# A change to a kernel

A Trainium2 kernel in raw Bass. Each change is traced through the code before it is run; then its result is given, and at the end why.

## The inputs

From the reference program:

~~~python
kernel_name = 'mk_perceiver_d2_seqx_r8_4d8f72'
~~~

The reference program's inputs, by name, type and shape:

~~~text
x: float32 [32, 64, 128]
ctx_1024: float32 [32, 128, 128]
mask_Bx1xSxS2_ik1: int32 [32, 1, 64, 128]
L0_xattn_WQ: float32 [128, 1024]
L0_xattn_WK: float32 [128, 1024]
L0_xattn_WV: float32 [128, 1024]
L0_xattn_WO: float32 [1024, 128]
L0_xattn_bO: float32 [128]
L0_attn_scale1: float32 [128]
L0_attn_scale2: float32 [128]
L0_attn_gamma: float32 [128]
L0_attn_qkv_w: float32 [384, 128]
L0_attn_proj_w: float32 [128, 128]
L0_attn_proj_b: float32 [128]
L0_attn_conv1_w: float32 [256, 128]
L0_attn_conv1_b: float32 [256]
L0_attn_conv2_w: float32 [128, 256]
L0_attn_conv2_b: float32 [128]
L0_ffn_router_w: float32 [128, 4]
L0_ffn_router_b: float32 [4]
L0_ffn_wq: float32 [4, 128, 128]
L0_ffn_bq: float32 [4, 128]
L0_ffn_wk: float32 [4, 128, 128]
L0_ffn_bk: float32 [4, 128]
L0_ffn_wv: float32 [4, 128, 128]
L0_ffn_bv: float32 [4, 128]
L0_ffn_wo: float32 [4, 128, 128]
L0_ffn_bo: float32 [4, 128]
L1_xattn_W_out: float32 [128, 128]
L1_xattn_b_out: float32 [128]
L1_attn_Wq: float32 [128, 128]
L1_attn_bq: float32 [128]
L1_attn_Wk: float32 [128, 128]
L1_attn_bk: float32 [128]
L1_attn_Wv: float32 [128, 128]
L1_attn_bv: float32 [128]
L1_attn_Wo: float32 [128, 128]
L1_attn_bo: float32 [128]
L1_attn_rel_emb: float32 [511, 8]
L1_ffn_ln1_weight: float32 [128]
L1_ffn_ln1_bias: float32 [128]
L1_ffn_ln2_weight: float32 [128]
L1_ffn_ln2_bias: float32 [128]
L1_ffn_qkv_weight: float32 [256, 128]
L1_ffn_proj_weight: float32 [128, 128]
L1_ffn_router_weight: float32 [128, 8]
L1_ffn_moe_w1: float32 [8, 128, 512]
L1_ffn_moe_w2: float32 [8, 512, 128]
~~~

## The kernel

This version passes the check below. Parts that the changes do not touch are left out, as marked.

~~~python
from contextlib import ExitStack
import concourse.bass as bass
from concourse import mybir
from concourse.alu_op_type import AluOpType as ALU
ACT = mybir.ActivationFunctionType
AX = mybir.AxisListType
F32 = mybir.dt.float32
BF16 = mybir.dt.bfloat16
I32 = mybir.dt.int32
U32 = mybir.dt.uint32
B, S, D = 32, 64, 128
KEYS = 128
# ... lines 13 to 15 left out
P = 128
TILES = B * S // P
# ... lines 18 to 23 left out
E1, TOPK, FFN = 8, 2, 512
# ... lines 25 to 28 left out
PACK = [("ident", 128), ("WQT", 1024), ("WKT", 1024), ("WVT", 1024), ("WO", 1024),
# ... lines 30 to 41 left out
WCOLS = _at
# ... lines 43 to 74 left out
def wait(eng, sem, value):
# ... lines 76 to 78 left out
    else:
        assert value.min_val > 0, "a wait in a loop has to be on a count above zero"
    eng.wait_ge(sem, value)
class Chain:
    def __init__(self, sem):
        self.sem, self.n = sem, 0
    def link(self, eng, ins):
        ins.then_inc(self.sem, 1)
        self.n += 1
        eng.wait_ge(self.sem, self.n)
def bc(ap, shape):
    return ap.broadcast_to(shape)
def build(nc, A, out):
    es = ExitStack()
    with es:
        def sb(name, shape, dt=F32):
            return es.enter_context(nc.sbuf_tensor(name, shape, dt))
        held = []
        def sems(st, prefix, names):
            got = {x: nc.alloc_semaphore(prefix + x) for x in names.split()}
            held.extend(got.values())
            return got
        def clear_semaphores():
            nc.clear_and_free_semaphores(held)
            nc.all_engine_barrier()
            held.clear()
        W = sb("W", [P, WCOLS])
        R = sb("R", [P, RCOLS])
        X = sb("X", [P, TILES, D])
        XnT = sb("XnT", [D, TILES * P])
        nhalf = sb("nhalf", [P, TILES])
        early = es.enter_context(ExitStack())
        ctx = early.enter_context(nc.sbuf_tensor("ctx", [KEYS, B, D], F32))
        ctxT = early.enter_context(nc.sbuf_tensor("ctxT", [D, B, KEYS], F32))
        def w(name, lo=0, n=None):
            o, width = OFF[name]
            return W[:, o + lo:o + (lo + n if n is not None else width)]
        def row(name, lo=0, n=None):
            o, width = ROFF[name]
            return R[:, o + lo:o + (lo + n if n is not None else width)]
        ident = w("ident")
        psS = [es.enter_context(nc.psum_tensor(f"scores{i}", [P, UCOL], F32)) for i in range(2)]
        psT = es.enter_context(nc.psum_tensor("probsT", [P, UCOL], F32))
        psO = es.enter_context(nc.psum_tensor("mixed", [P, 512], F32))
        psM = es.enter_context(nc.psum_tensor("misc", [P, 512], F32))
        def dram(name, shape, dt=F32):
            return nc.dram_tensor(name, shape, dt, kind="Internal").ap()
        shared = dict(nc=nc, A=A, out=out, es=es, early=early, sb=sb, sems=sems, W=W, R=R, X=X, XnT=XnT, ctx=ctx, ctxT=ctxT, nhalf=nhalf, w=w, row=row,
                     ident=ident, psS=psS, psT=psT, psO=psO, psM=psM, dram=dram)
        K = type("K", (), shared)
        load(K)
        stages = [stage_cross_wide, stage_linear, stage_mlp, stage_expert_attention, stage_cross_masked,
                  stage_relative, stage_causal, stage_moe]
        for f in stages:
            f(K)
            if f is stage_cross_masked:
                early.close()
            if f in (stage_mlp, stage_relative):
                clear_semaphores()
def load(K):
    nc = K.nc
    K.load = K.sems(K.es, "load_", "x weights first rest const")
    s = K.load
    with nc.Block() as block:
        @block.sync
        def _(sp):
            sp.dma_start(K.X[:, :, :], K.A["x"].rearrange("t p d -> p t d")).then_inc(s["x"], 16)
            sp.dma_start(K.W[:, 0:P], K.A["wpack"][:, 0:P]).then_inc(s["x"], 16)
            sp.dma_start(K.W[:, P:EARLY], K.A["wpack"][:, P:EARLY]).then_inc(s["weights"], 16)
            sp.dma_start(K.ctxT[:, :, :], K.A["ctxT"].rearrange("b d k -> d b k")).then_inc(s["first"], 16)
            sp.dma_start(K.ctx[:, :, :], K.A["ctx"].rearrange("b k d -> k b d")).then_inc(s["first"], 16)
            sp.dma_start(K.R[:, :], K.A["rpack"].partition_broadcast(P)).then_inc(s["first"], 16)
            sp.dma_start(K.W[:, EARLY:], K.A["wpack"][:, EARLY:]).then_inc(s["rest"], 16)
            sp.wait_ge(s["x"], 32)
        @block.gpsimd
        def _(pool):
            pool.memset(K.nhalf[:, :], -0.5).then_inc(s["const"], 1)
            pool.wait_ge(s["const"], 1)
def norm_stats(dve, stats, st6, mv, src, groups, var_ready):
    for t in range(TILES):
        last = dve.bn_stats(st6[:, t, :], src[:, t, :])
    last.then_inc(stats, 1)
    dve.wait_ge(stats, 1)
    for t in range(TILES):
# ... lines 163 to 168 stand in the diff
    groups = TILES // G
    src = K.X if src is None else src
    with ExitStack() as st:
        s = K.sems(st, tag, "stats scaled var vareps rstd normed turned copied logits logitsout xT")
        sb = lambda n, sh: st.enter_context(nc.sbuf_tensor(tag + n, sh, F32))
        st6, mv, rstd = sb("st6", [P, TILES, 6]), sb("mv", [P, TILES, 2]), sb("rstd", [P, TILES])
        xn = sb("xn", [P, TILES, D]) if keep is None else keep
        xT = sb("xT", [P, 2, G * P])
        with nc.Block() as block:
            @block.vector
            def _(dve):
                def logits(g):
                    dve.wait_ge(s["logits"], g + 1)
                    dve.tensor_copy(router[2][:, g * G:(g + 1) * G, :],
                                    K.psO[:, 0:G * router[1]].rearrange("p (g e) -> p g e", g=G)).then_inc(s["logitsout"], 1)
                norm_stats(dve, s["stats"], st6, mv, src, groups, s["var"])
                for g in range(groups):
                    dve.wait_ge(s["rstd"], g + 1)
                    for t in range(g * G, (g + 1) * G):
                        last = dve.tensor_scalar(xn[:, t, :], src[:, t, :], mv[:, t, 0:1], rstd[:, t:t + 1],
                                                 ALU.subtract, ALU.mult)
                    if affine is not None:
                        rows = xn[:, g * G:(g + 1) * G, :]
                        for i, (op, v) in enumerate(((ALU.mult, affine[0]), (ALU.add, affine[1]))):
                            last.then_inc(s["scaled"], 1)
                            dve.wait_ge(s["scaled"], 2 * g + i + 1)
                            last = dve.tensor_tensor(rows, rows, bc(K.row(v).unsqueeze(1), [P, G, D]), op)
                    last.then_inc(s["normed"], 1)
                    if router is not None and g:
                        logits(g - 1)
                if router is not None:
# ... lines 200 to 205 stand in the diff
                    for i in range(G):
                        last = pe.transpose(K.psS[g % 2][:, i * P:(i + 1) * P], xn[:, g * G + i, :], K.ident)
                    last.then_inc(s["turned"], 1)
                    if router is not None:
                        pe.wait_ge(s["xT"], g + 1)
                        wait(pe, s["logitsout"], g)
                        for i in range(G):
# ... lines 213 to 218 stand in the diff
                    act.wait_ge(s["turned"], g + 1)
                    if router is not None:
                        wait(act, s["logits"], g - 1)
                        act.copy(xT[:, g % 2, :], K.psS[g % 2][:, 0:G * P]).then_inc(s["xT"], 1)
                    act.copy(K.XnT[:, g * G * P:(g + 1) * G * P], K.psS[g % 2][:, 0:G * P]).then_inc(s["copied"], 1)
            @block.gpsimd
            def _(pool):
                for g in range(groups):
                    tiles = slice(g * G, (g + 1) * G)
                    pool.wait_ge(s["var"], g + 1)
                    pool.tensor_scalar(rstd[:, tiles], mv[:, tiles, 1], LN_EPS, None, ALU.add).then_inc(s["vareps"], 1)
                    pool.wait_ge(s["vareps"], g + 1)
                    pool.tensor_tensor(rstd[:, tiles], rstd[:, tiles], K.nhalf[:, tiles], ALU.pow).then_inc(s["rstd"], 1)
UNIT_SEMS = "scored maxed shifted exped turned tcopied mixed recip normed "
class Attention:
    def __init__(self, K, st, s, tag, total, keys, scale, cols=UCOL):
        self.K, self.s, self.total, self.keys, self.scale, self.cols = K, s, total, keys, scale, cols
        self.groups = cols // keys
        nc = K.nc
        self.P = st.enter_context(nc.sbuf_tensor(tag + "P", [P, 2, cols], F32))
        self.PT = st.enter_context(nc.sbuf_tensor(tag + "PT", [P, 2, cols], F32))
        self.mx = st.enter_context(nc.sbuf_tensor(tag + "mx", [P, 2, self.groups], F32))
        self.banks = (cols + 511) // 512
    def scores_free(self, pe, a):
        wait(pe, self.s["shifted" if self.bias is None else "biased"], a.n - 1)
    def shift(self, dve, a):
        if not a.inside(self.total):
            return
        s, g = self.s, self.groups
        sc = self.K.psS[a.up][:, 0:self.cols].rearrange("p (g k) -> p g k", g=g)
        pr = self.P[:, a.up, :].rearrange("p (g k) -> p g k", g=g)
        mx = self.mx[:, a.up, :]
        top = bc(mx.unsqueeze(2), [P, g, self.keys])
        dve.wait_ge(s["scored"], a.n + 1)
        if self.bias is not None:
            wait(dve, s["turned"], (a.n - 1) * self.banks)
            self.bias(dve, a, pr, sc).then_inc(s["biased"], 1)
            dve.wait_ge(s["biased"], a.n + 1)
            sc = pr
        wait(dve, s["shifted"], a.n - 1)
        dve.tensor_reduce(mx, sc, AX.X, ALU.max).then_inc(s["maxed"], 1)
        if self.bias is None:
            wait(dve, s["turned"], (a.n - 1) * self.banks)
        dve.wait_ge(s["maxed"], a.n + 1)
        dve.tensor_tensor(pr, sc, top, ALU.subtract).then_inc(s["shifted"], 1)
    def exp(self, act, a):
        if not a.inside(self.total):
            return
        act.wait_ge(self.s["shifted"], a.n + 1)
        act.activation(self.P[:, a.up, :], self.P[:, a.up, :], ACT.Exp, scale=self.scale).then_inc(self.s["exped"], 1)
    def turn(self, pe, a):
        if not a.inside(self.total):
            return
        pe.wait_ge(self.s["exped"], a.n + 1)
        for b in range(self.banks):
            wait(pe, self.s["tcopied"], (a.n - 1) * self.banks + b + 1)
            for c in range(4):
                i = 4 * b + c
                last = pe.transpose(self.K.psT[:, i * P:(i + 1) * P], self.P[:, a.up, i * P:(i + 1) * P], self.K.ident)
            last.then_inc(self.s["turned"], 1)
    def tcopy(self, act, a):
        if not a.inside(self.total):
            return
        for b in range(self.banks):
            act.wait_ge(self.s["turned"], a.n * self.banks + b + 1)
            wait(act, self.s[self.reader[0]], (a.n - 1) * self.reader[1])
            act.copy(self.PT[:, a.up, b * 512:(b + 1) * 512], self.K.psT[:, b * 512:(b + 1) * 512]).then_inc(
                self.s["tcopied"], 1)
    bias = None
    reader = "mixed", 1
def stage_cross_wide(K):
    layer_norm(K, "n1_")
    nc, w = K.nc, K.w
    with ExitStack() as st:
        s = K.sems(st, "c1_", UNIT_SEMS + "chain cin pre preout gt gtout read rtout scaled y yout xin")
        sb = lambda n, sh, dt=F32: st.enter_context(nc.sbuf_tensor("c1_" + n, sh, dt))
        AQ = sb("AQ", [P, HEADS, D])
        VO = sb("VO", [P, HEADS, D])
        xs = sb("xs", [P, 2, P])
        GT = sb("GT", [P, 2, TB, HEADS, S])
# ... lines 299 to 304 left out
        M = K.psM
        at.reader = "read", 2
        ahead = [K.psM, K.psO]
# ... lines 308 to 477 left out
def bank_views(K):
    return [K.psS[0][:, 0:512], K.psS[0][:, 512:1024], K.psS[1][:, 0:512], K.psS[1][:, 512:1024],
            K.psT[:, 0:512], K.psT[:, 512:1024], K.psO[:, :], K.psM[:, :]]
def stage_linear(K):
# ... lines 482 to 484 left out
    K.Xmid = K.early.enter_context(nc.sbuf_tensor("Xmid", [P, TILES, D], F32))
    with ExitStack() as st:
# ... lines 487 to 501 left out
        with nc.Block() as block:
# ... lines 503 to 654 left out
            def _(pe):
                def turn(a):
# ... lines 657 to 660 left out
                    for i in range(G):
                        last = pe.transpose(pT[:, i * P:(i + 1) * P], xn[:, a.par, i, :], K.ident)
# ... lines 663 to 672 left out
                def oturn(a):
# ... lines 674 to 677 left out
                    for i in range(G):
                        last = pe.transpose(pO[:, i * P:(i + 1) * P], o[:, a.par, i, :], K.ident)
# ... lines 680 to 722 left out
def stage_mlp(K):
# ... lines 724 to 726 left out
    with ExitStack() as st:
# ... lines 728 to 736 left out
        with nc.Block() as block:
# ... lines 738 to 822 left out
            def _(pe):
                def turn(a):
# ... lines 825 to 828 left out
                    for i in range(G):
                        last = pe.transpose(pT[a.par][:, i * P:(i + 1) * P], xn[:, a.par, i, :], K.ident)
# ... lines 831 to 839 left out
                def down(a):
                    if not inside(a):
                        return
                    pe.wait_ge(s["gelu"], 2 * (a.n + 1))
                    wait(pe, s["ya"], a.n - 1)
                    for i in range(G):
                        for c in range(2):
                            last = pe.matmul(pY[a.par][:, i * D:(i + 1) * D], hT[:, a.par, c, i * P:(i + 1) * P],
                                             w("conv2T", c * P, P), start=(c == 0), stop=(c == 1))
                    last.then_inc(s["y"], 1)
                def step(a):
                    down(a.plus(-1))
                    up(a)
                    turn(a.plus(1))
                pe.wait_ge(s["weights"], 1)
                turn(At(0, 0, 1))
                run_units(pe, 1, GROUPS, step, 1)
def rank_columns(dve, ch, rank, less, l, E):
    ch.link(dve, dve.memset(less[:, :, :, :], 0.0))
    shape = [P, TILES, E]
    for e in range(E):
        le = l[:, :, e:e + 1]
        if e + 1 < E:
            last = dve.tensor_tensor(less[:, :, e + 1:, e], l[:, :, e + 1:], bc(le, [P, TILES, E - e - 1]), ALU.is_le)
        if e:
            last = dve.tensor_tensor(less[:, :, 0:e, e], l[:, :, 0:e], bc(le, [P, TILES, e]), ALU.is_lt)
    ch.link(dve, last)
    ch.link(dve, dve.tensor_reduce(rank, less[:, :, :, :], AX.X, ALU.add))
def stage_expert_attention(K):
    nc, w, row = K.nc, K.w, K.row
    K.late = K.sems(K.es, "late_", "context")
    K.mask = K.early.enter_context(nc.sbuf_tensor("mask", [P, TILES, KEYS], I32))
    K.ctxS = K.early.enter_context(nc.sbuf_tensor("ctxS", [P, TILES, 2, KEYS], F32))
    with ExitStack() as keep:
        rt = lambda n, sh, dt=F32: keep.enter_context(nc.sbuf_tensor("e3_" + n, sh, dt))
        logits = rt("logits", [P, TILES, E0])
        layer_norm(K, "n3_", router=(w("rw"), E0, logits))
        wtok = rt("wtok", [P, TILES, E0])
        neg, batch = rt("neg", [P, TILES * E0, S], BF16), rt("batch", [P, P], BF16)
        Vbd = rt("Vbd", [P, 2, E0, PAIRS, TB, 2, HD + 1])
        bvb = rt("bvb", [P, E0, P])
        with ExitStack() as st:
            s = K.sems(st, "r3_", "chain shifted exped negated turned copied stored row cleared zeroed batch biases")
            sb = lambda n, sh, dt=F32: st.enter_context(nc.sbuf_tensor("r3_" + n, sh, dt))
            mx, ex, rank = sb("mx", [P, TILES]), sb("ex", [P, TILES, E0]), sb("rank", [P, TILES, E0])
            less, negm = sb("less", [P, TILES, E0, E0]), sb("negm", [P, TILES * E0])
            negT = sb("negT", [TILES * E0, P], BF16)
            scratch = K.dram("hbm_negT", (TB, TILES * E0, S), BF16)
            with nc.Block() as block:
                @block.vector
                def _(dve):
                    ch = Chain(s["chain"])
                    ch.link(dve, dve.tensor_tensor(logits[:, :, :], logits[:, :, :],
                                                   bc(row("rb").unsqueeze(1), [P, TILES, E0]), ALU.add))
                    ch.link(dve, dve.tensor_reduce(mx[:, :], logits[:, :, :], AX.X, ALU.max))
                    dve.tensor_tensor(ex[:, :, :], logits[:, :, :], bc(mx[:, :].unsqueeze(2), [P, TILES, E0]),
                                      ALU.subtract).then_inc(s["shifted"], 1)
                    rank_columns(dve, ch, rank[:, :, :], less, logits, E0)
                    ch.link(dve, dve.tensor_scalar(rank[:, :, :], rank[:, :, :], float(TOPK), None, ALU.is_lt))
                    dve.tensor_scalar(negm[:, :], rank[:, :, :].rearrange("p t e -> p (t e)"), 1.0, -NEG0, ALU.subtract,
                                      ALU.mult).then_inc(s["negated"], 1)
                    dve.wait_ge(s["exped"], 1)
                    ch.link(dve, dve.tensor_reduce(mx[:, :], ex[:, :, :], AX.X, ALU.add))
                    ch.link(dve, dve.reciprocal(mx[:, :], mx[:, :]))
                    ch.link(dve, dve.tensor_tensor(ex[:, :, :], ex[:, :, :], rank[:, :, :], ALU.mult))
                    ch.link(dve, dve.tensor_tensor(wtok[:, :, :], ex[:, :, :], bc(mx[:, :].unsqueeze(2), [P, TILES, E0]),
                                                   ALU.mult))
                @block.gpsimd
                def _(pool):
                    pool.memset(neg[:, :, :].rearrange("p r k -> p (r k)").bitcast(F32), 0.0).then_inc(s["cleared"], 1)
                    pool.memset(Vbd[:, :, :, :, :, :, :], 0.0).then_inc(s["zeroed"], 1)
                    pool.wait_ge(s["zeroed"], 1)
                    for hh in range(2):
                        pool.memset(Vbd[64 * hh:64 * hh + 64, :, :, :, :, hh, HD].rearrange("p x e c b -> p (x e c b)"), 1.0).then_inc(
                            s["zeroed"], 1)
                        pool.wait_ge(s["zeroed"], hh + 2)
                @block.tensor
                def _(pe):
                    for e in range(E0):
                        last = pe.transpose(K.psO[:, e * P:(e + 1) * P], row("bv", e * D, D), K.ident)
# ... lines 920 to 925 stand in the diff
                    act.activation(ex[:, :, :], ex[:, :, :], ACT.Exp).then_inc(s["exped"], 1)
                    act.wait_ge(s["turned"], 1)
                    act.copy(negT[:, :], K.psM[0:TILES * E0, 0:P]).then_inc(s["copied"], 1)
                    act.wait_ge(s["biases"], 1)
                    act.copy(bvb[:, :, :], K.psO[:, :].rearrange("p (e d) -> p e d", e=E0))
                    act.wait_ge(s["batch"], 16)
                    act.copy(batch[:, :], w("batch"))
                @block.sync
                def _(sp):
                    lo = OFF["batch"][0]
                    sp.dma_start(K.W[64:64 + TB, lo:lo + P], K.A["wpack"][0:TB, lo:lo + P]).then_inc(s["batch"], 16)
                    sp.wait_ge(s["copied"], 1)
                    sp.dma_start(scratch.rearrange("b r k -> r b k"), negT[:, :].rearrange("r (b k) -> r b k", b=TB)).then_inc(
                        s["stored"], 16)
                    sp.wait_ge(s["stored"], 16)
                    sp.wait_ge(s["cleared"], 1)
                    for r in range(2):
                        sp.dma_start(neg[64 * r:64 * r + TB, :, :], scratch).then_inc(s["row"], 16)
                    sp.wait_ge(s["row"], 32)
                    sp.dma_start(K.mask[:, :, :], K.A["mask"].rearrange("t p k -> p t k")).then_inc(K.late["context"], 16)
                    sp.dma_start(K.ctxS[:, :, :, :], K.A["ctxS"]).then_inc(K.late["context"], 16)
        with ExitStack() as st:
            s = K.sems(st, "e3_", "bias biasout scored maxed shifted exped turned tcopied mixed wo recip normed "
                                  "q qout k kout v vout kbd weighted oT oTc wb ysum xsum")
            sb = lambda n, sh, dt=F32: st.enter_context(nc.sbuf_tensor("e3_" + n, sh, dt))
            U, TOTAL, TILE_S = E0, TILES * E0, 4
            QT, Ks = sb("QT", [P, 2, E0, P]), sb("Ks", [P, 2, E0, P])
            RK = sb("RK", [P, 2, TB, 8, S])
            Pr, PT = sb("P", [P, 2, UCOL]), sb("PT", [P, 2, UCOL])
            mx = sb("mx", [P, 2, HEADS])
            rl, o = sb("rl", [P, 2, PAIRS, 2]), sb("o", [P, 2, E0, D])
            oT, ya = sb("oT", [D, E0, P]), sb("ya", [P, D])
            boe, wb, yb = sb("boe", [P, E0, D]), sb("wb", [P, E0, D]), sb("yb", [P, 2, D])
            M = K.psM
            xs = lambda t: K.XnT[:, t * P:(t + 1) * P]
            with nc.Block() as block:
                @block.gpsimd
                def _(pool):
                    def keys(n):
                        if n >= TOTAL:
                            return
                        t, e = divmod(n, U)
                        pool.wait_ge(s["kout"], t + 1)
                        wait(pool, s["scored"], TILE_S * (n - 1))
                        pool.tensor_tensor(RK[:, n % 2, :, :, :],
                                           bc(Ks[:, t % 2, e, :].rearrange("p (b k) -> p b k", b=TB).unsqueeze(2), [P, TB, 8, S]),
                                           bc(w("mask8").unsqueeze(1).unsqueeze(3), [P, TB, 8, S]), ALU.mult).then_inc(
                                               s["kbd"], 1)
                    def weigh(t):
                        pool.wait_ge(s["normed"], U * (t + 1))
                        ob = o[:, t % 2, :, :]
                        pool.tensor_tensor(ob, ob, bc(wtok[:, t, :].unsqueeze(2), [P, E0, D]), ALU.mult).then_inc(
                            s["weighted"], 1)
                    def biases(t):
                        wait(pool, s["wb"], 3 * t)
                        pool.tensor_tensor(wb[:, :, :], boe[:, :, :], bc(wtok[:, t, :].unsqueeze(2), [P, E0, D]),
                                           ALU.mult).then_inc(s["wb"], 1)
                        pool.wait_ge(s["wb"], 3 * t + 1)
                        pool.tensor_tensor(wb[:, 0:2, :], wb[:, 0:2, :], wb[:, 2:4, :], ALU.add).then_inc(s["wb"], 1)
                        pool.wait_ge(s["wb"], 3 * t + 2)
                        wait(pool, s["ysum"], t - 1)
                        pool.tensor_tensor(yb[:, t % 2, :], wb[:, 0, :], wb[:, 1, :], ALU.add).then_inc(s["wb"], 1)
                    keys(0)
                    pool.wait_ge(s["biasout"], 1)
                    for n in range(TOTAL + U):
                        t, u = divmod(n, U)
                        keys(n + 1)
                        if u == 1 and t >= 1:
                            weigh(t - 1)
                        if u == 2 and t >= 1:
                            biases(t - 1)
                @block.tensor
                def _(pe):
                    def biases():
                        for e in range(E0):
                            last = pe.matmul(M[:, e * P:(e + 1) * P], bvb[:, e, :], w("wo", e * D, D), start=True, stop=True)
                        last.then_inc(s["bias"], 1)
                    def queries(t):
                        if t >= TILES:
                            return
# ... lines 1006 to 1041 left out
                    def turn(n):
# ... lines 1043 to 1045 left out
                        for half in range(2):
                            wait(pe, s["tcopied"], 2 * (n - 1) + half + 1)
                            for c in range(4 * half, 4 * half + 4):
                                last = pe.transpose(K.psT[:, c * P:(c + 1) * P], Pr[:, n % 2, c * P:(c + 1) * P], K.ident)
# ... lines 1050 to 1073 left out
                    def oturn(t):
# ... lines 1075 to 1078 left out
                        for e in range(E0):
                            last = pe.transpose(M[:, e * P:(e + 1) * P], o[:, t % 2, e, :], K.ident)
# ... lines 1081 to 1206 left out
def stage_cross_masked(K):
    layer_norm(K, "n4_")
    nc, w, row = K.nc, K.w, K.row
    with ExitStack() as st:
# ... lines 1211 to 1219 left out
        M = K.psM
        with nc.Block() as block:
# ... lines 1222 to 1248 left out
            def _(pe):
# ... lines 1250 to 1279 left out
                def oturn(a):
# ... lines 1281 to 1284 left out
                    pe.transpose(M[:, 0:P], o[:, a.par, :], K.ident).then_inc(s["oT"], 1)
# ... lines 1286 to 1323 left out
            def _(dve):
                dve.wait_ge(K.late["context"], 32)
                dve.tensor_copy(identb[:, :], K.ident).then_inc(s["masked"], 1)
# ... lines 1327 to 1360 left out
def project(K, tag, QT, KT, V, wq, wk, wv, bq=None, bk=None, bv=None):
# ... lines 1362 to 1417 left out
def stage_relative(K):
    layer_norm(K, "n5_")
    nc, w, row = K.nc, K.w, K.row
    with ExitStack() as keep:
# ... lines 1422 to 1480 left out
        with ExitStack() as st:
# ... lines 1482 to 1491 left out
            M = K.psM
# ... lines 1493 to 1496 left out
            with nc.Block() as block:
# ... lines 1498 to 1525 left out
                def _(pe):
# ... lines 1527 to 1553 left out
                    def oturn(a):
# ... lines 1555 to 1558 left out
                        pe.transpose(M[:, 0:P], o[:, a.par, :], K.ident).then_inc(s["oT"], 1)
# ... lines 1560 to 1700 left out
def stage_causal(K):
    nc, w, row = K.nc, K.w, K.row
    K.H = K.es.enter_context(nc.sbuf_tensor("H", [P, TILES, D], F32))
# ... lines 1704 to 1706 left out
    with ExitStack() as st:
# ... lines 1708 to 1716 left out
        Pr, PT, mx = sb("P", [P, 2, UCOL]), sb("PT", [P, 2, UCOL]), sb("mx", [P, 2, 32])
# ... lines 1718 to 1721 left out
        with nc.Block() as block:
# ... lines 1723 to 1738 left out
            def _(pe):
# ... lines 1740 to 1773 left out
                def turn(n):
# ... lines 1775 to 1777 left out
                    for half in range(2):
                        wait(pe, s["tcopied"], 2 * (n - 1) + half + 1)
                        for c in range(4 * half, 4 * half + 4):
                            last = pe.transpose(K.psT[:, c * P:(c + 1) * P], Pr[:, n % 2, c * P:(c + 1) * P], K.ident)
# ... lines 1782 to 1802 left out
                def out(n):
# ... lines 1804 to 1807 left out
                    for x in range(T2):
                        last = pe.matmul(K.psM[:, x * P:(x + 1) * P], oT[:, n % 2, x * P:(x + 1) * P], w("proj5T"), start=True,
# ... lines 1810 to 1851 left out
            def _(dve):
# ... lines 1853 to 1879 left out
                def finish(n):
# ... lines 1881 to 1885 left out
                    dve.tensor_tensor(K.H[:, tiles, :], K.psM[:, 0:256].rearrange("p (t d) -> p t d", t=T2), K.H[:, tiles, :],
# ... lines 1887 to 1890 left out
                    finish(n - 4)
                    shift(n)
                    normalise(n - 2)
    regroup(K, "b6_", [(K.X, K.X), (K.H, K.H)], True)
def stage_moe(K):
    nc, w, row = K.nc, K.w, K.row
    SPARE = SLOTS
    xe = K.dram("hbm_slots", (SLOTS + TOPK * TILES * P, D))
    ye = K.dram("hbm_results", (SLOTS, D))
    with ExitStack() as keep:
        rt = lambda n, sh, dt=F32: keep.enter_context(nc.sbuf_tensor("f7_" + n, sh, dt))
        logits, X2 = rt("logits", [P, TILES, E1]), rt("X2", [P, TILES, D])
        layer_norm(K, "n7_", router=(w("rw5"), E1, logits), keep=X2, src=K.H, affine=("ln2w", "ln2b"))
        weight = rt("weight", [P, TOPK, TILES])
        into, back = rt("into", [P, TOPK, TILES], U32), rt("back", [P, TOPK, TILES], U32)
        with ExitStack() as st:
            s = K.sems(st, "r7_", "chain shifted exped counted summed zeroed zstored placed scattered")
            sb = lambda n, sh, dt=F32: st.enter_context(nc.sbuf_tensor("r7_" + n, sh, dt))
            mx, ex, rank = sb("mx", [P, TILES]), sb("ex", [P, TILES, E1]), sb("rank", [P, TILES, E1])
            less, pick = sb("less", [P, TILES, E1, E1]), sb("pick", [P, TOPK, TILES, E1])
            count, run = sb("count", [P, TILES, E1]), sb("run", [P, 2, TILES, E1])
            pos, tmp = sb("pos", [P, 2, TILES, E1]), sb("tmp", [P, TOPK, 3, TILES, E1])
            picked, fits = sb("picked", [P, TOPK, 3, TILES]), sb("fits", [P, TOPK, TILES])
            idx, zero = sb("idx", [P, TOPK, 2, TILES]), sb("zero", [P, D])
            TE = [P, TILES, E1]
            with nc.Block() as block:
                @block.vector
                def _(dve):
                    ch = Chain(s["chain"])
                    dve.memset(zero[:, :], 0.0).then_inc(s["zeroed"], 1)
                    ch.link(dve, dve.tensor_reduce(mx[:, :], logits[:, :, :], AX.X, ALU.max))
                    dve.tensor_tensor(ex[:, :, :], logits[:, :, :], bc(mx[:, :].unsqueeze(2), TE), ALU.subtract).then_inc(
                        s["shifted"], 1)
                    rank_columns(dve, ch, rank[:, :, :], less, logits, E1)
                    for k in range(TOPK):
                        last = dve.tensor_scalar(pick[:, k, :, :], rank[:, :, :], float(k), None, ALU.is_equal)
                    ch.link(dve, last)
                    dve.tensor_tensor(count[:, :, :], pick[:, 0, :, :], pick[:, 1, :, :], ALU.add).then_inc(s["counted"], 1)
                    dve.wait_ge(s["summed"], 1)
                    total = K.psM[:, 0:P].rearrange("p (t e) -> p t e", t=TILES)
                    ch.link(dve, dve.tensor_copy(run[:, 0, :, :], total))
                    half = 0
                    for d in (1, 2, 4, 8):
                        dve.tensor_tensor(run[:, 1 - half, d:, :], run[:, half, d:, :], run[:, half, 0:TILES - d, :], ALU.add)
                        ch.link(dve, dve.tensor_copy(run[:, 1 - half, 0:d, :], run[:, half, 0:d, :]))
                        half = 1 - half
                    ch.link(dve, dve.tensor_tensor(run[:, half, :, :], run[:, half, :, :], total, ALU.subtract))
                    before = K.psO[:, 0:P].rearrange("p (t e) -> p t e", t=TILES)
                    ch.link(dve, dve.tensor_tensor(pos[:, 0, :, :], run[:, half, :, :], before, ALU.add))
                    ch.link(dve, dve.tensor_scalar(run[:, half, 0, :], w("expert"), float(CAP), None, ALU.mult))
                    ch.link(dve, dve.tensor_tensor(pos[:, 1, :, :], pos[:, 0, :, :],
                                                   bc(run[:, half, 0, :].unsqueeze(1), TE), ALU.add))
                    dve.wait_ge(s["exped"], 1)
                    for k in range(TOPK):
                        for i, v in enumerate((pos[:, 0, :, :], pos[:, 1, :, :], ex[:, :, :])):
                            last = dve.tensor_tensor(tmp[:, k, i, :, :], pick[:, k, :, :], v, ALU.mult)
                    ch.link(dve, last)
                    ch.link(dve, dve.tensor_reduce(picked[:, :, :, :], tmp[:, :, :, :, :], AX.X, ALU.add))
                    ch.link(dve, dve.tensor_scalar(fits[:, :, :], picked[:, :, 0, :], float(CAP), None, ALU.is_lt))
                    ch.link(dve, dve.tensor_tensor(idx[:, :, 1, :], picked[:, :, 1, :], fits[:, :, :], ALU.mult))
                    for k in range(TOPK):
                        last = dve.tensor_scalar(idx[:, k, 0, :], w("token"), float(SPARE + k * TILES * P), None, ALU.add)
                    ch.link(dve, last)
                    ch.link(dve, dve.tensor_scalar(tmp[:, :, 0, :, 0], fits[:, :, :], -1.0, 1.0, ALU.mult, ALU.add))
                    ch.link(dve, dve.tensor_tensor(idx[:, :, 0, :], idx[:, :, 0, :], tmp[:, :, 0, :, 0], ALU.mult))
                    ch.link(dve, dve.tensor_tensor(idx[:, :, 0, :], idx[:, :, 0, :], idx[:, :, 1, :], ALU.add))
                    dve.tensor_copy(back[:, :, :], idx[:, :, 1, :])
                    dve.tensor_copy(into[:, :, :], idx[:, :, 0, :]).then_inc(s["placed"], 1)
                    ch.link(dve, dve.tensor_tensor(mx[:, :], picked[:, 0, 2, :], picked[:, 1, 2, :], ALU.add))
                    ch.link(dve, dve.reciprocal(mx[:, :], mx[:, :]))
                    ch.link(dve, dve.tensor_tensor(weight[:, :, :], picked[:, :, 2, :],
                                                   bc(mx[:, :].unsqueeze(1), [P, TOPK, TILES]), ALU.mult))
                    ch.link(dve, dve.tensor_tensor(weight[:, :, :], weight[:, :, :], fits[:, :, :], ALU.mult))
                @block.scalar
                def _(act):
                    act.wait_ge(s["shifted"], 1)
                    act.activation(ex[:, :, :], ex[:, :, :], ACT.Exp).then_inc(s["exped"], 1)
                @block.tensor
                def _(pe):
                    pe.wait_ge(s["counted"], 1)
# ... lines 1971 to 1976 stand in the diff
                    sp.dma_start(xe[0:SLOTS, :].rearrange("(p r) d -> p r d", p=P),
                                 bc(zero[:, :].unsqueeze(1), [P, SLOTS // P, D])).then_inc(s["zstored"], 16)
                @block.gpsimd
                def _(pool):
                    pool.wait_ge(s["placed"], 1)
                    pool.wait_ge(s["zstored"], 16)
                    for t in range(TILES):
                        for k in range(TOPK):
                            pool.indirect_dma_start(xe, bass.IndirectOffsetOnAxis(ap=into[:, k, t:t + 1], axis=0),
                                                    X2[:, t, :], None).then_inc(s["scattered"], 16)
                    pool.wait_ge(s["scattered"], 16 * TILES * TOPK)
        with ExitStack() as st:
            s = K.sems(st, "e7_", "xin0 xin1 w1in0 w1in1 w2in0 w2in1 turned xT h gelu y yout stored0 stored1")
            sb = lambda n, sh, dt=F32: st.enter_context(nc.sbuf_tensor("e7_" + n, sh, dt))
            R, FC = CAP // P, FFN // P
            xin, xT = sb("xin", [P, 2, R, D]), sb("xT", [D, 2, CAP])
            w1, w2 = sb("w1", [D, 2, FFN]), sb("w2", [P, 2, FC, D])
            hT, yo = sb("hT", [P, 2, FC, CAP]), sb("yo", [P, 2, R, D])
            psH = [K.psS[1], K.psT]
            def experts(eng, step):
                for e in range(2):
                    step(e, e, 0, True)
                for p in range(1, E1 // 2 - 1):
                    for j in range(2):
                        step(p * 2 + j, j, p, True)
                for j in range(2):
                    step(E1 - 2 + j, j, E1 // 2 - 1, j == 0)
            with nc.Block() as block:
                @block.sync
                def _(sp):
                    def value(x):
                        return x if isinstance(x, int) else sp.snap(x)
                    def load(e, par):
                        used = [value(e - 1), value(FC * (e - 1)), value(e - 1)]
                        src = [value(e * (CAP * D)), value(e * (D * FFN)), value(e * (FFN * D))]
                        wait(sp, s["turned"], used[0])
                        sp.dma_start(xin[:, par, :, :], bass.AP(xe.tensor, src[0], [[D, P], [P * D, R], [1, D]])).then_inc(
                            s[f"xin{par}"], 16)
                        wait(sp, s["h"], used[1])
                        sp.dma_start(w1[:, par, :], bass.AP(K.A["w1"].tensor, src[1], [[FFN, D], [1, FFN]])).then_inc(
                            s[f"w1in{par}"], 16)
                        wait(sp, s["y"], used[2])
                        sp.dma_start(w2[:, par, :, :], bass.AP(K.A["w2"].tensor, src[2], [[FC * D, P], [D, FC], [1, D]])).then_inc(
                            s[f"w2in{par}"], 16)
                    def store(e, par):
                        ready, dst = value(e + 1), value(e * (CAP * D))
                        sp.wait_ge(s["yout"], ready)
                        sp.dma_start(bass.AP(ye.tensor, dst, [[D, P], [P * D, R], [1, D]]), yo[:, par, :, :]).then_inc(
                            s[f"stored{par}"], 16)
                    load(0, 0)
                    load(1, 1)
                    store(0, 0)
                    for p in range(1, E1 // 2):
                        load(p * 2, 0)
                        store(p * 2 - 1, 1)
                        load(p * 2 + 1, 1)
                        store(p * 2, 0)
                    store(E1 - 1, 1)
                    for par in range(2):
                        sp.wait_ge(s[f"stored{par}"], 16 * E1 // 2)
                @block.tensor
                def _(pe):
                    def turn(e, par, used):
                        pe.wait_ge(s[f"xin{par}"], 16 * (used + 1))
                        wait(pe, s["xT"], e)
                        for r in range(R):
                            last = pe.transpose(K.psS[0][:, r * P:(r + 1) * P], xin[:, par, r, :], K.ident)
                        last.then_inc(s["turned"], 1)
                    def step(e, par, used, more):
                        pe.wait_ge(s["xT"], e + 1)
                        pe.wait_ge(s[f"w1in{par}"], 16 * (used + 1))
                        for f in range(FC):
                            wait(pe, s["gelu"], FC * e + f - 1)
                            for lo, n in ((0, 512), (512, CAP - 512)):
                                last = pe.matmul(psH[f % 2][:, lo:lo + n], w1[:, par, f * P:(f + 1) * P],
                                                 xT[:, par, lo:lo + n], start=True, stop=True)
                            last.then_inc(s["h"], 1)
                        if more:
                            turn(e + 1, 1 - par, used + par)
                        pe.wait_ge(s["gelu"], FC * (e + 1))
                        pe.wait_ge(s[f"w2in{par}"], 16 * (used + 1))
                        wait(pe, s["yout"], e)
                        for r in range(R):
                            dst = K.psO[:, r * D:(r + 1) * D] if r < 4 else K.psM[:, 0:D]
# ... lines 2061 to 2075 left out
                def _(dve):
# ... lines 2077 to 2080 left out
                    def step(e, par, used, more):
# ... lines 2082 to 2086 left out
                        dve.tensor_copy(yo[:, par, 4, :], K.psM[:, 0:D]).then_inc(s["yout"], 1)
                    rows_in(0, 0)
                    experts(dve, step)
        with ExitStack() as st:
            s = K.sems(st, "f7_", "gathered0 gathered1 gathered2 gathered3 weighted added stored")
            got = st.enter_context(nc.sbuf_tensor("f7_got", [P, TILES, TOPK, D], F32))
            PARTS = 4
            per = TILES // PARTS
            with nc.Block() as block:
                @block.gpsimd
                def _(pool):
                    for t in range(TILES):
                        for k in range(TOPK):
# ... lines 2100 to 2103 left out
                def _(dve):
                    for part in range(PARTS):
                        tiles = slice(part * per, (part + 1) * per)
                        dve.wait_ge(s[f"gathered{part}"], 16 * per * TOPK)
                        for k in range(TOPK):
# ... lines 2109 to 2112 left out
                        for k in range(TOPK):
                            dve.tensor_tensor(K.X[:, tiles, :], K.X[:, tiles, :], got[:, tiles, k, :], ALU.add).then_inc(
                                s["added"], 1)
                            dve.wait_ge(s["added"], TOPK * part + k + 1)
                @block.sync
                def _(sp):
                    dst = K.out.rearrange("(t b) q d -> (b q) t d", b=TB)
                    for part in range(PARTS):
                        tiles = slice(part * per, (part + 1) * per)
                        sp.wait_ge(s["added"], TOPK * (part + 1))
                        sp.dma_start(dst[:, tiles, :], K.X[:, tiles, :]).then_inc(s["stored"], 16)
                    sp.wait_ge(s["stored"], 16 * PARTS)
def kernel(**inputs):
# ... lines 2126 to 2136 left out
    pack = {
        "WQT": chunked(I["L0_xattn_WQ"].T, 8), "WKT": chunked(I["L0_xattn_WK"].T, 8), "WVT": chunked(I["L0_xattn_WV"].T, 8),
        "WO": chunked(I["L0_xattn_WO"], 8),
        "ident": np.eye(P, dtype=f), "headmask": (p[:, None] // HD == np.arange(HEADS)).astype(f),
# ... lines 2141 to 2182 left out
~~~

## The check

Each version is built for the chip and then run in the instruction-level simulator with its race detector on. The run must end, and the outputs must be finite and agree with the reference within bounds. A version can fail by a data race, a semaphore race, a deadlock, NaN or inf, wrong values, a read of memory that it has not written, or a refusal by the build. The simulator fills memory that was never written with NaN and refuses most reads of bytes that still belong to an earlier tile. The race detector takes semaphore waits and drains, with what follows from them, as order. Queue order serves between TensorE's matmuls and transposes, except in the row-tile case below; on another engine it does not order a compute instruction's write after an earlier compute instruction's read, whatever the distance. It also counts as data races, when nothing orders them, two engines on one PSUM bank and 32-partition quadrant, reads included; two matmuls from different row tiles of one tiling mode into one bank and quadrant; and two Pool instructions in which different Q7 cores both read or both write the same 16 partitions, the cores being counted from each operand's start partition. A wait on an engine's compute instruction covers its earlier compute instructions. Most reads of SBUF or PSUM bytes last written under another tensor's name are refused, padding included.

## Change 1, to the kernel above

~~~diff
--- before.py
+++ after.py
@@ -163,6 +163,9 @@
         last = dve.bn_aggr(mv[:, t, :], st6[:, t, :])
         if (t + 1) % (TILES // groups) == 0:
             last.then_inc(var_ready, 1)
+def keep_warm(K, pe, count):
+    for _ in range(count):
+        pe.matmul(K.psM[:, 0:256], K.ident, K.W[:, 0:256], start=True, stop=True)
 def layer_norm(K, tag, router=None, keep=None, src=None, affine=None):
     nc = K.nc
     G = 4
@@ -200,6 +203,7 @@
                     logits(groups - 1)
             @block.tensor
             def _(pe):
+                keep_warm(K, pe, 4)
                 for g in range(groups):
                     pe.wait_ge(s["normed"], g + 1)
                     wait(pe, s["copied"], g - 1)
@@ -213,6 +217,7 @@
                             last = pe.matmul(K.psO[:, i * router[1]:(i + 1) * router[1]], xT[:, g % 2, i * P:(i + 1) * P],
                                              router[0], start=True, stop=True)
                         last.then_inc(s["logits"], 1)
+                    keep_warm(K, pe, 2)
             @block.scalar
             def _(act):
                 for g in range(groups):
@@ -920,6 +925,8 @@
                     last.then_inc(s["biases"], 1)
                     pe.wait_ge(s["negated"], 1)
                     pe.transpose(K.psM[0:TILES * E0, 0:P], negm[:, :], K.ident).then_inc(s["turned"], 1)
+                    pe.wait_ge(s["copied"], 1)
+                    keep_warm(K, pe, 10)
                 @block.scalar
                 def _(act):
                     act.wait_ge(s["shifted"], 1)
@@ -1971,6 +1978,8 @@
                     cnt = count[:, :, :].rearrange("p t e -> p (t e)")
                     pe.matmul(K.psO[:, 0:P], w("tri"), cnt, start=True, stop=True)
                     pe.matmul(K.psM[:, 0:P], w("ones"), cnt, start=True, stop=True).then_inc(s["summed"], 1)
+                    pe.wait_ge(s["scattered"], 16 * TILES * TOPK - 16 * 6)
+                    keep_warm(K, pe, 10)
                 @block.sync
                 def _(sp):
                     sp.wait_ge(s["zeroed"], 1)
~~~

### Trace

1. Hunks in order.
- `keep_warm(K, pe, count)` is new. It issues matmuls into `K.psM[:, 0:256]`, stationary `K.ident` (W columns 0-127), moving `K.W[:, 0:256]`. It has no semaphores.
- `layer_norm` PE, before the loop: four such matmuls.
- `layer_norm` PE, end of each g: two more.
- Stage r3_: after the `turned` transpose, a wait on `copied` >= 1, then ten.
- Stage r7_: after `summed`, a wait on `scattered` >= 16·16·2 − 96 = 416, then ten.

2. Operand legality. With P = 128 the stationary operand is 128x128 and the moving one 128x256, both fp32 in SBUF. The output is 256·4 = 1024 bytes in one 2 KiB bank. The Trainium skill's PSUM page allows up to 512 fp32 columns per matmul. Every call has `start=True, stop=True`, so none accumulates on stale data. This closes: the form is legal.

3. Who writes W columns 0-255 before the first call? `load` issues `K.W[:, 0:P]` on `x`, then `K.W[:, P:EARLY]` on `weights`, and `K.W[:, EARLY:]` on `rest`. The only SP wait there is `sp.wait_ge(s["x"], 32)`, covering X and columns 0-127. The Pool waits only on its memset. PACK begins with ident (128 columns) and then WQT (1024), so columns 128-255 are the start of WQT. They arrive through a DMA that counts on `weights` or, if EARLY were small, on `rest`. Neither is waited for in `load`.

4. What runs next on PE? `load(K)` is followed by `stage_cross_wide`, whose first line is `layer_norm(K, "n1_")`. Its PE body now starts with `keep_warm(K, pe, 4)`, ahead of `pe.wait_ge(s["normed"], 1)`. Could a block boundary order it after the weights DMA? A boundary orders engines; the DMA's landing is signalled by its own semaphore. The skill's DMA page says the full completion count is the ordering available, and that an order on the same queue does not serve. SP's wait on `x` says nothing about the third DMA, issued later and possibly still moving. So the first matmul reads W[:, 128:256] while the DMA may be writing it.

5. Does the in-loop call have the same gap? For g = 0 in n1_, PE passes `normed` >= 1. That follows `rstd`, `vareps`, `var` and `stats`, all from DVE and Pool work on X, `mv` and `nhalf`. None waits on `weights`. The same holds for g = 1 to 3. These calls read columns 128-255 unordered too. In the passing code, the n1_ PE touches only `K.ident`, which `x` covers. The overlap in step 4 is therefore new.

6. Does psM collide inside `layer_norm`? Its ScalarE reads `psS[g % 2]`, and DVE reads `psO` for router logits. psM is touched by PE alone. An earlier stage's readers of psM belong to earlier blocks, and later PE writes follow in queue order. The boundary's exact code is not printed; nothing printed suggests an overlap.

7. r3_: ScalarE reads psM in `act.copy(negT[:, :], K.psM[0:TILES * E0, 0:P])`, 64 partitions, and raises `copied`. PE waits for `copied` >= 1 before the ten matmuls, so write follows read. `copied` comes from `turned`, raised before the wait: no cycle. The other ScalarE read is psO, another bank. The SP DMA in this block writes the `batch` columns, beyond ident and WQT. That closes.

8. r7_: DVE reads psM twice as `total`, the last time in the subtraction before `before`. Those reads precede `placed`; Pool waits on `placed` before scattering, so any `scattered` count orders them. No deadlock: Pool needs nothing from PE after `summed`. But is 416 a sound threshold? The loop issues 32 scatters, each +16, with no wait between them, for a total of 512. The value 416 is 26·16, yet increments from any of the 32 can make it up: 26 whole DMAs, or parts of more. The DMA page warns that engines finish independently and that several DMAs sharing one semaphore can fill a partial count. Pool's own wait at 512 takes every increment; the new one at 416 does not. This wait can be met by different increments, a semaphore race late in the run.

9. Ranking. The unordered read of W[:, 128:256] comes in the first layer norm, well before r7_. Its bytes may also still be unfilled, which would appear as an unwritten read, but the missing order between DMA write and PE read exists whatever the timing. The 416 wait is a second fault, reached in the last stage. The forecast is a data race on W between the weights load and the first warming matmuls.

Verdict before the run: it fails with a data race (chance of passing: 4 in 100).

### Result

The version read memory that it had not written, or went out of bounds.

~~~text
RuntimeError: Attempt to read data for sbuf tensor W (id: 6) accessed memory that's partially uninitialized
~~~

## Trying a fix

Steps 3 to 5 found this: tensor W in the message is `K.W[:, 0:256]` in `keep_warm`, of which only columns 0-127 are covered by `x`; hence "partially uninitialized". The repair reads `K.ident` alone, and also raises step 8's threshold from 416 to 512.

~~~diff
--- before.py
+++ after.py
@@ -165,6 +165,6 @@
             last.then_inc(var_ready, 1)
 def keep_warm(K, pe, count):
-    for _ in range(count):
-        pe.matmul(K.psM[:, 0:256], K.ident, K.W[:, 0:256], start=True, stop=True)
+    for _ in range(2 * count):
+        pe.matmul(K.psM[:, 0:P], K.ident, K.ident, start=True, stop=True)
 def layer_norm(K, tag, router=None, keep=None, src=None, affine=None):
     nc = K.nc
@@ -1979,5 +1979,5 @@
                     pe.matmul(K.psO[:, 0:P], w("tri"), cnt, start=True, stop=True)
                     pe.matmul(K.psM[:, 0:P], w("ones"), cnt, start=True, stop=True).then_inc(s["summed"], 1)
-                    pe.wait_ge(s["scattered"], 16 * TILES * TOPK - 16 * 6)
+                    pe.wait_ge(s["scattered"], 16 * TILES * TOPK)
                     keep_warm(K, pe, 10)
                 @block.sync
~~~

Both operands are now the 128 columns that `sp.wait_ge(s["x"], 32)` covers, and twice the calls stream the same number of columns. The wait at 512 counts every increment of 32 scatters, so none can stand in for another. No cycle arises, since Pool waits for nothing from PE after `summed`. The remaining risk is a reader of `psM` in the left-out lines that the block boundaries do not order. Chance of passing: 92 in 100.

The patched version passed the check.

The run confirms the patch, which was not run on a chip: each byte that `keep_warm` reads is now covered by `x`, a cure that keeps all four groups of warming calls. The raised wait was not tested alone, so step 8's semaphore race is not proven. At 512 the matmuls of the r7_ call, now twenty because the loop runs `2 * count` times, start only once all 32 scatters have landed, which gives up their overlap with the last of them.

## Why change 1 failed

The deciding rule is the check's refusal to read memory that the run has not written. Before the change the PE of the `n1_` layer norm read `K.ident` alone from `K.W`, and SP's wait on `x` in `load` ordered those bytes. That the reader is one of the first four matmuls is likely, as the message names no instruction.

On a chip the Trainium skill's DMA page takes data as landed only at the full completion count, so the read could meet stale bytes. They would reach only the `K.psM` scratch, whose values no printed line uses before a `start=True` write replaces them in the places shown. Damage to the output is therefore unclear, and not run.

The trace in hindsight. Steps 3 to 5 found the bytes, the missing wait and the place. Step 9 then chose the wrong class: it named the possibility of "an unwritten read" but ranked the missing order above it. The check refuses a read of unwritten memory when it is met, and the first four matmuls wait for nothing after `load`, while the `weights` DMA is issued third on SP. The trace never asked which complaint comes first when the read precedes the landing.

Step 8 claimed a semaphore race at the wait for 416. An increment that a wait does not count is safe when it is ordered after the wait, or after the increments that the wait counted. The 32 scatters have nothing between them, so the increments left over are ordered after neither, and the reasoning holds. No run shows it: the first stopped at the unwritten read, and the patched version waits for 512, where no increment is left uncounted. Step 6 rested on a block boundary whose code is not printed; the patched run, which still writes `K.psM` at the same places, reported no overlap there.

To carry over. When added work reads a buffer, match every column of its operands to a write whose completion is ordered before the read; if part of the range has none, the run has not written it earlier, and the read can come before the write itself, forecast an unwritten read before a race.
